# A change to a kernel

A Trainium2 kernel in Tile. Each change is traced through the code before it is run; then its result is given, and at the end why.

## The inputs

The reference program's inputs, by name, type and shape:

~~~text
L0_attn_x: float32 [4, 1024, 128]
L0_attn_W_in: float32 [128, 512]
L0_attn_conv_w: float32 [256, 4]
L0_attn_conv_b: float32 [256]
L0_attn_W_xproj: float32 [256, 40]
L0_attn_W_dt: float32 [8, 256]
L0_attn_b_dt: float32 [256]
L0_attn_A_log: float32 [256, 16]
L0_attn_D: float32 [256]
L0_attn_W_out: float32 [256, 128]
L0_ffn_wg: float32 [128, 8]
L0_ffn_w1: float32 [8, 128, 512]
L0_ffn_b1: float32 [8, 512]
L0_ffn_w2: float32 [8, 512, 128]
L0_ffn_b2: float32 [8, 128]
L1_attn_Wq: float32 [128, 128]
L1_attn_Wk: float32 [128, 128]
L1_attn_Wv: float32 [128, 128]
L1_attn_Wo: float32 [128, 128]
L1_attn_Wf1: float32 [128, 8]
L1_attn_Wf2: float32 [8, 128]
L1_attn_Wg1: float32 [128, 8]
L1_attn_Wg2: float32 [8, 128]
L1_attn_norm_weight: float32 [128]
L1_ffn_phi_w: float32 [2048, 128]
L1_ffn_phi_b: float32 [2048]
L1_ffn_expert_w: float32 [64, 128, 128]
L1_ffn_expert_b: float32 [64, 128]
~~~

## The kernel

This version passes the check below. Parts that the changes do not touch are left out, as marked.

~~~python
from contextlib import ExitStack
import concourse.bass as bass
import concourse.tile as tile
from concourse import mybir
from concourse._compat import with_exitstack
from concourse.masks import make_identity, make_upper_triangular
F32 = mybir.dt.float32
I32 = mybir.dt.int32
AF = mybir.ActivationFunctionType
ALU = mybir.AluOpType
AX = mybir.AxisListType
PSUM = bass.MemoryType.PSUM
DRAM = bass.MemoryType.DRAM
P = 128
B, S, D = 4, 1024, 128
T = B * S
NT = T // P
EPS = 1e-5
E, K, H, CAP = 8, 2, 512, 1024
NHC = H // P
NSLOT = E * CAP
NSB = NSLOT // P
DI, DS, DC, DR = 256, 16, 4, 8
NC = DI // P
NE, PS = 64, 32
NS = NE * PS
NSC = NS // P
NH, HD = 16, 8
COLS = {}
# ... lines 30 to 42 left out
NCOLS = _n
@with_exitstack
def macaron_kernel(ctx: ExitStack, tc: tile.TileContext, a: dict, out: bass.AP):
    nc = tc.nc
    const = ctx.enter_context(tc.tile_pool(name="const", bufs=1))
    small = ctx.enter_context(tc.tile_pool(name="small", bufs=2))
    dram = ctx.enter_context(tc.tile_pool(name="dram", bufs=1, space=DRAM))
    x = const.tile([P, NT, D], F32, name="x")
# ... lines 51 to 53 left out
    def load(name, shape, pool=const):
        t = pool.tile(shape, F32, name=name, tag=name)
        nc.scalar.dma_start(out=t, in_=a[name])
        return t
    cols = load("cols", [P, NCOLS])
    wg = load("wg", [D, E])
    ident = const.tile([P, P], F32, name="ident")
    make_identity(nc, ident)
    eps_t = const.tile([P, 1], F32, name="eps_t")
    nc.gpsimd.memset(eps_t, EPS)
    def ln_stats():
        mv = small.tile([P, NT, 2], F32, name="mv")
        for j in range(NT):
            st = small.tile([P, 6], F32, name="st", bufs=4)
            nc.vector.bn_stats(st, x[:, j, :])
            nc.vector.bn_aggr(mv[:, j, :], st)
        rstd = small.tile([P, NT], F32, name="rstd")
        nc.scalar.activation(rstd, mv[:, :, 1], AF.Sqrt, bias=eps_t)
        nc.vector.reciprocal(rstd, rstd)
        return mv, rstd
    def ln_apply(dst, j, mv, rstd):
        nc.vector.tensor_scalar(
            dst, x[:, j, :], mv[:, j, 0:1], rstd[:, j : j + 1], ALU.subtract, ALU.mult
        )
    def moe_layer(w1, w2, b2, tag):
        xn_d = dram.tile([T, D], F32, name=f"xn_d{tag}")
        eo_d = dram.tile([NSLOT, D], F32, name=f"eo_d{tag}")
        mv, rstd = ln_stats()
        with ExitStack() as s:
            rp = s.enter_context(tc.tile_pool(name=f"route{tag}", bufs=1))
            idx = rp.tile([P, NSB], I32, name="idx")
            slot_i = rp.tile([P, K, NT], I32, name="slot_i")
            gate = rp.tile([P, K, NT], F32, name="gate")
            with ExitStack() as s1:
                tp = s1.enter_context(tc.tile_pool(name=f"rtmp{tag}", bufs=1))
                wk = s1.enter_context(tc.tile_pool(name=f"rwork{tag}", bufs=3))
                ps = s1.enter_context(tc.tile_pool(name=f"rps{tag}", bufs=2, space=PSUM))
                ps1 = s1.enter_context(tc.tile_pool(name=f"rps1{tag}", bufs=1, space=PSUM))
                tri = tp.tile([P, P], F32, name="tri")
                make_upper_triangular(nc, tri, val=1.0, diag=False)
                ones = tp.tile([P, P], F32, name="ones")
                nc.gpsimd.memset(ones, 1.0)
                iota = tp.tile([P, P], F32, name="iota")
# ... lines 97 to 100 left out
                tok = tp.tile([P, NT], F32, name="tok")
# ... lines 102 to 105 left out
                rev = tp.tile([P, E], F32, name="rev")
# ... lines 107 to 110 left out
                keep = tp.tile([P, E, K * NT], F32, name="keep")
                nc.gpsimd.memset(keep, 1.0)
                nc.gpsimd.memset(keep[:, :, 0:1], 0.0)
                lg = ps1.tile([P, NT, E], F32, name="lg")
                xn_v = xn_d.rearrange("(j p) d -> p j d", p=P)
                for j in range(0, NT, 4):
                    xn = wk.tile([P, 4, D], F32, name="xn")
                    pt = ps.tile([P, 4, P], F32, name="pt")
# ... lines 119 to 122 left out
                    xT = wk.tile([P, 4, P], F32, name="xT")
# ... lines 124 to 128 left out
                sc = tp.tile([P, NT, E], F32, name="sc")
                m = tp.tile([P, K, NT], F32, name="m")
                t1 = tp.tile([P, NT], F32, name="t1")
# ... lines 132 to 142 left out
                mask = tp.tile([P, E, K, NT], F32, name="mask")
                ei = tp.tile([P, K, NT], F32, name="ei")
                eq = tp.tile([P, NT, E], F32, name="eq")
# ... lines 146 to 165 left out
                pre = ps1.tile([P, E * K * NT], F32, name="pre")
                nc.tensor.matmul(pre, tri, mask_f, start=True, stop=True)
                tot_p = ps1.tile([P, E * K * NT], F32, name="tot_p")
                nc.tensor.matmul(tot_p, ones, mask_f, start=True, stop=True)
                tot = tp.tile([P, E * K * NT], F32, name="tot")
                nc.scalar.copy(tot, tot_p)
                pos = tp.tile([P, E * K * NT], F32, name="pos")
# ... lines 173 to 178 left out
                loc = tp.tile([P, K * NT], F32, name="loc")
# ... lines 180 to 182 left out
                valid = tp.tile([P, K * NT], F32, name="valid")
                nc.vector.tensor_scalar(valid, loc, float(CAP), None, ALU.is_lt)
                nc.vector.tensor_scalar(loc, loc, float(CAP - 1), None, ALU.min)
                slot = tp.tile([P, K * NT], F32, name="slot")
# ... lines 187 to 191 left out
                t2 = tp.tile([P, NT], F32, name="t2")
# ... lines 193 to 200 left out
                sd = tp.tile([P, K * NT], F32, name="sd")
# ... lines 202 to 205 left out
                sd_i = tp.tile([P, K * NT], I32, name="sd_i")
                nc.vector.tensor_copy(sd_i, sd)
                hl_i = tp.tile([P, 2, K * NT], I32, name="hl_i")
# ... lines 209 to 214 left out
                hl = tp.tile([P, 2, K * NT], F32, name="hl")
                nc.vector.tensor_copy(hl, hl_i)
                inv = ps1.tile([P, NSB], F32, name="inv")
                for c in range(K * NT):
                    lo = wk.tile([P, P], F32, name="lo")
# ... lines 220 to 222 left out
                    hi = wk.tile([P, NSB], F32, name="hi")
# ... lines 224 to 231 left out
            with ExitStack() as s1:
                gp = s1.enter_context(tc.tile_pool(name=f"gath{tag}", bufs=8))
                wk = s1.enter_context(tc.tile_pool(name=f"ework{tag}", bufs=2))
                ps = s1.enter_context(tc.tile_pool(name=f"eps{tag}", bufs=2, space=PSUM))
                psh = s1.enter_context(tc.tile_pool(name=f"epsh{tag}", bufs=3, space=PSUM))
                eo_v = eo_d.rearrange("(c p) d -> p c d", p=P)
                for blk in range(NSB // 4):
                    e = blk * 4 * P // CAP
                    pt = ps.tile([P, 4, P], F32, name="pt")
                    for i in range(4):
                        c = blk * 4 + i
                        g = gp.tile([P, D], F32, name="g")
# ... lines 244 to 252 left out
                    dT = wk.tile([P, 4 * P], F32, name="dT")
                    nc.vector.tensor_copy(dT, pt.rearrange("p i q -> p (i q)"))
                    hT = wk.tile([P, NHC, 4 * P], F32, name="hT")
                    for hc in range(NHC):
                        ph = psh.tile([P, 4 * P], F32, name="ph")
# ... lines 258 to 264 left out
                    po = ps.tile([P, 4, D], F32, name="po")
# ... lines 266 to 274 left out
                    eo = wk.tile([P, 4, D], F32, name="eo", bufs=3)
# ... lines 276 to 279 left out
                for j in range(NT):
                    for k in range(K):
                        g = gp.tile([P, D], F32, name="r")
# ... lines 283 to 294 left out
    def mamba_layer():
        mv, rstd = ln_stats()
        with ExitStack() as s:
            wp = s.enter_context(tc.tile_pool(name="mw", bufs=1))
            bp = s.enter_context(tc.tile_pool(name="mb", bufs=1))
            wk = s.enter_context(tc.tile_pool(name="mwork", bufs=2))
            ps = s.enter_context(tc.tile_pool(name="mps", bufs=2, space=PSUM))
            psb = s.enter_context(tc.tile_pool(name="mpsb", bufs=2, space=PSUM))
            psy = s.enter_context(tc.tile_pool(name="mpsy", bufs=1, space=PSUM))
# ... lines 304 to 306 left out
            w_out = load("w_out", [P, NC, D], wp)
            def col(name, c):
                i = COLS[name].start + c
                return cols[:, i : i + 1]
            A = wp.tile([P, NC * DS], F32, name="A")
            nc.scalar.activation(A, cols[:, COLS["A_log"]], AF.Exp)
            nc.vector.tensor_scalar(A, A, -1.0, None, ALU.mult)
            for b in range(B):
                xT = bp.tile([P, S], F32, name="xT")
                for j in range(0, S // P, 4):
                    pt = ps.tile([P, 4, P], F32, name="pt", tag="mm")
                    for i in range(4):
                        xn = wk.tile([P, D], F32, name="xn", bufs=4)
# ... lines 320 to 324 left out
                up = bp.tile([P, NC, DC - 1 + S], F32, name="up")
                nc.gpsimd.memset(up[:, :, 0 : DC - 1], 0.0)
                zs = bp.tile([P, NC, S], F32, name="zs")
                uc = bp.tile([P, NC, S], F32, name="uc")
                for q in range(2 * NC):
                    c = q % NC
                    for h in range(2):
                        pu = ps.tile([P, 512], F32, name="pu", tag="mm")
# ... lines 333 to 354 left out
                dt = bp.tile([DR, S], F32, name="dt")
                Bm = bp.tile([DS, S], F32, name="Bm")
                Cm = bp.tile([DS, S], F32, name="Cm")
                for h in range(2):
                    hs = slice(h * 512, (h + 1) * 512)
                    for dst, o, n in ((dt, 0, DR), (Bm, DR, DS), (Cm, DR + DS, DS)):
                        pp = ps.tile([P, 512], F32, name="pp", tag="mm")
                        for c in range(NC):
                            nc.tensor.matmul(
                                pp[:n, :], w_x[:, c, o : o + n], uc[:, c, hs],
                                start=(c == 0), stop=(c == NC - 1),
                            )
                        nc.scalar.copy(dst[:, hs], pp[:n, :])
                delta = bp.tile([P, NC, S], F32, name="delta")
                du = bp.tile([P, NC, S], F32, name="du")
                vs, es, ws, ls = [], [], [], []
                for c in range(NC):
                    v = wk.tile([P, S], F32, name="v", tag="dA", bufs=3)
                    e = wk.tile([P, S], F32, name="e", tag="dBu")
                    for h in range(2):
                        hs = slice(h * 512, (h + 1) * 512)
                        pd = ps.tile([P, 512], F32, name="pd", tag="mm")
                        nc.tensor.matmul(
                            pd, w_dt[:, c * P : (c + 1) * P], dt[:, hs],
                            start=True, stop=True,
                        )
                        nc.scalar.activation(
                            v[:, hs], pd, AF.Identity, bias=col("b_dt", c)
                        )
                        nc.scalar.activation(e[:, hs], pd, AF.Abs, bias=col("b_dt", c))
                    vs.append(v)
                    es.append(e)
                for c in range(NC):
                    nc.scalar.activation(es[c], es[c], AF.Exp, scale=-1.0)
                for c in range(NC):
                    w = wk.tile([P, S], F32, name="w", tag="h", bufs=3)
                    nc.vector.tensor_scalar(w, es[c], 1.0, None, ALU.add)
                    l = wk.tile([P, S], F32, name="l", tag="hc")
                    nc.scalar.activation(l, w, AF.Ln)
                    nc.vector.scalar_tensor_tensor(
                        w, w, -1.0, es[c], ALU.add, ALU.subtract
                    )
                    ws.append(w)
                    ls.append(l)
                for c in range(NC):
                    nc.scalar.activation(es[c], ls[c], AF.Exp, scale=-1.0)
                    nc.vector.tensor_tensor(ws[c], ws[c], es[c], ALU.mult)
                    nc.vector.tensor_tensor(ls[c], ls[c], ws[c], ALU.subtract)
                    nc.vector.scalar_tensor_tensor(
                        delta[:, c, :], vs[c], 0.0, ls[c], ALU.max, ALU.add
                    )
                    nc.vector.tensor_tensor(
                        du[:, c, :], delta[:, c, :], uc[:, c, :], ALU.mult
                    )
                py = psy.tile([P, NC, S], F32, name="py")
                for n in range(DS):
                    bcs = []
                    for src, nm in ((Bm, "Bs"), (Cm, "Cs")):
                        t = wk.tile([P, S], F32, name=nm)
                        for h in range(2):
                            hs = slice(h * 512, (h + 1) * 512)
                            pb = psb.tile([P, 512], F32, name="pb")
                            nc.tensor.matmul(
                                pb, ident[:DS, n : n + 1].to_broadcast([DS, P]),
                                src[:, hs], start=True, stop=True,
                            )
                            nc.scalar.copy(t[:, hs], pb)
                        bcs.append(t)
                    Bs, Cs = bcs
                    for c in range(NC):
                        dA = wk.tile([P, S], F32, name="dA", tag="dA", bufs=3)
                        nc.scalar.activation(
                            dA, delta[:, c, :], AF.Exp,
                            scale=A[:, c * DS + n : c * DS + n + 1],
                        )
                        dBu = wk.tile([P, S], F32, name="dBu", tag="dBu")
                        nc.vector.tensor_tensor(dBu, du[:, c, :], Bs, ALU.mult)
                        hst = wk.tile([P, S], F32, name="hst", tag="h", bufs=3)
                        nc.vector.tensor_tensor_scan(
                            hst, dA, dBu, 0.0, ALU.mult, ALU.add
                        )
                        hc = wk.tile([P, S], F32, name="hc", tag="hc")
                        nc.gpsimd.tensor_tensor(hc, hst, Cs, ALU.mult)
                        for h in range(2):
                            hs = slice(h * 512, (h + 1) * 512)
                            nc.tensor.matmul(
                                py[:, c, hs], ident, hc[:, hs],
                                start=(n == 0), stop=(n == DS - 1),
                            )
                for c in range(NC):
                    nc.vector.scalar_tensor_tensor(
                        uc[:, c, :], uc[:, c, :], col("D", c), py[:, c, :],
                        ALU.mult, ALU.add,
                    )
                    nc.vector.tensor_tensor(
                        zs[:, c, :], zs[:, c, :], uc[:, c, :], ALU.mult
                    )
                for j in range(0, S // P, 4):
                    po = ps.tile([P, 4, D], F32, name="po", tag="mm")
                    for i in range(4):
                        ts = slice((j + i) * P, (j + i + 1) * P)
                        for c in range(NC):
                            nc.tensor.matmul(
                                po[:, i, :], zs[:, c, ts], w_out[:, c, :],
                                start=(c == 0), stop=(c == NC - 1),
                            )
                    jj = b * (S // P) + j
                    nc.vector.tensor_tensor(
                        x[:, jj : jj + 4, :], x[:, jj : jj + 4, :], po, ALU.add
                    )
    def soft_layer(phiT, phib, ew, eb, tag, last=False):
        mv, rstd = ln_stats()
        with ExitStack() as s:
            sp = s.enter_context(tc.tile_pool(name=f"soft{tag}", bufs=1))
            xT = sp.tile([P, T], F32, name="xT")
            yt = sp.tile([P, NSC, D], F32, name="yt")
            smod = sp.tile([P, 4, PS], F32, name="smod")
            sm0 = sp.tile([P, PS], F32, name="sm0")
            nc.vector.tensor_reduce(
                sm0, ident.rearrange("p (g s) -> p s g", s=PS), AX.X, ALU.add
            )
            nc.vector.tensor_copy(smod, sm0.unsqueeze(1).to_broadcast([P, 4, PS]))
            with ExitStack() as s1:
                mp = s1.enter_context(tc.tile_pool(name=f"smid{tag}", bufs=1))
                xs = mp.tile([P, NS], F32, name="xs")
                with ExitStack() as s2:
                    d1 = s2.enter_context(tc.tile_pool(name=f"sd{tag}", bufs=2))
                    xnp = s2.enter_context(tc.tile_pool(name=f"sxn{tag}", bufs=3))
                    psx = s2.enter_context(
                        tc.tile_pool(name=f"spsx{tag}", bufs=1, space=PSUM)
                    )
                    ps = s2.enter_context(
                        tc.tile_pool(name=f"sps{tag}", bufs=2, space=PSUM)
                    )
                    px = psx.tile([P, NS], F32, name="px")
                    HS = NS // 2
                    NG = HS // PS
                    for j0 in range(0, NT, 4):
                        xn = xnp.tile([P, 4, D], F32, name="xn")
                        pt = ps.tile([P, HS], F32, name="pt", tag="l")
                        for i in range(4):
                            ln_apply(xn[:, i, :], j0 + i, mv, rstd)
                            nc.tensor.transpose(
                                pt[:, i * P : (i + 1) * P], xn[:, i, :], ident
                            )
                        nc.scalar.copy(xT[:, j0 * P : (j0 + 4) * P], pt[:, : 4 * P])
                        for i in range(4):
                            j = j0 + i
                            for hf in range(2):
                                l = ps.tile([P, HS], F32, name="l", tag="l")
                                for q in range(2):
                                    o = hf * HS + q * 512
                                    lq = l[:, q * 512 : (q + 1) * 512]
                                    nc.tensor.matmul(
                                        lq, xT[:, j * P : (j + 1) * P],
                                        phiT[:, o : o + 512], start=True, stop=False,
                                    )
                                    nc.tensor.matmul(
                                        lq, ident[:, 0:1].to_broadcast([P, P]),
                                        phib[:, o : o + 512], start=False, stop=True,
                                    )
                                l3 = l.rearrange("p (n s) -> p n s", s=PS)
                                mx = d1.tile([P, NG], F32, name="mx")
                                nc.vector.tensor_reduce(mx, l3, AX.X, ALU.max)
                                ex = d1.tile([P, NG, PS], F32, name="ex")
                                bc = [P, NG, PS]
                                nc.vector.tensor_tensor(
                                    ex, l3, mx.unsqueeze(2).to_broadcast(bc), ALU.subtract
                                )
                                nc.scalar.activation(ex, ex, AF.Exp)
                                sm = d1.tile([P, NG], F32, name="sm")
                                nc.vector.tensor_reduce(sm, ex, AX.X, ALU.add)
                                nc.vector.reciprocal(sm, sm)
                                dm = d1.tile([P, NG, PS], F32, name="dm")
                                nc.gpsimd.tensor_tensor(
                                    dm, ex, sm.unsqueeze(2).to_broadcast(bc), ALU.mult
                                )
                                dmf = dm.rearrange("p n s -> p (n s)")
                                for q in range(2):
                                    o = hf * HS + q * 512
                                    nc.tensor.matmul(
                                        px[:, o : o + 512], xn[:, i, :],
                                        dmf[:, q * 512 : (q + 1) * 512],
                                        start=(j == 0), stop=(j == NT - 1),
                                    )
                    for q in range(4):
                        qs = slice(q * 512, (q + 1) * 512)
                        nc.vector.tensor_scalar(
                            xs[:, qs], px[:, qs], -33000.0, 65000.0, ALU.max, ALU.min
                        )
                ps = s1.enter_context(tc.tile_pool(name=f"smps{tag}", bufs=2, space=PSUM))
                xt = mp.tile([P, NSC, D], F32, name="xt")
                smv = mp.tile([P, NSC, 2], F32, name="smv")
                for c in range(0, NSC, 4):
                    pt = ps.tile([P, 4, P], F32, name="pt")
                    for i in range(4):
                        nc.tensor.transpose(
                            pt[:, i, :], xs[:, (c + i) * P : (c + i + 1) * P], ident
                        )
                    nc.scalar.copy(xt[:, c : c + 4, :], pt)
                    for i in range(4):
                        st = small.tile([P, 6], F32, name="st", bufs=4)
                        nc.vector.bn_stats(st, xt[:, c + i, :])
                        nc.vector.bn_aggr(smv[:, c + i, :], st)
                srs = mp.tile([P, NSC], F32, name="srs")
                nc.scalar.activation(srs, smv[:, :, 1], AF.Sqrt, bias=eps_t)
                nc.vector.reciprocal(srs, srs)
                for c in range(0, NSC, 4):
                    pt = ps.tile([P, 4, P], F32, name="pt")
# ... lines 564 to 570 left out
                    for i in range(4):
                        nc.tensor.transpose(pt[:, i, :], xt[:, c + i, :], ident)
                    xq = mp.tile([P, 4 * P], F32, name="xq", bufs=2)
                    nc.vector.tensor_copy(xq, pt.rearrange("p i q -> p (i q)"))
                    pe = ps.tile([P, 4, D], F32, name="pe")
                    for i in range(4):
                        for g in range(4):
                            o = i * P + g * PS
                            nc.tensor.matmul(
                                pe[g * PS : (g + 1) * PS, i, :], xq[:, o : o + PS],
                                ew[:, (c + i) * 4 + g, :], start=True, stop=True,
                            )
                    nc.vector.tensor_tensor(
                        yt[:, c : c + 4, :], pe, eb[:, c : c + 4, :], ALU.add
                    )
            with ExitStack() as s1:
                lp = s1.enter_context(tc.tile_pool(name=f"sl{tag}", bufs=2))
                wk = s1.enter_context(tc.tile_pool(name=f"swk{tag}", bufs=2))
                psl = s1.enter_context(tc.tile_pool(name=f"spl{tag}", bufs=3, space=PSUM))
                psm = s1.enter_context(tc.tile_pool(name=f"spm{tag}", bufs=3, space=PSUM))
                psy = s1.enter_context(tc.tile_pool(name=f"spy{tag}", bufs=2, space=PSUM))
                TB = 512
                out_v = out.rearrange("b (j p) d -> p (b j) d", p=P)
                for t in range(T // TB):
                    L = lp.tile([P, NSC, TB], F32, name="L")
                    for c in range(NSC):
                        pl = psl.tile([P, TB], F32, name="pl")
                        nc.tensor.matmul(
                            pl, phiT[:, c * P : (c + 1) * P], xT[:, t * TB : (t + 1) * TB],
                            start=True, stop=True,
                        )
                        i = COLS["phi_b"].start + c
                        nc.scalar.activation(
                            L[:, c, :], pl, AF.Identity, bias=cols[:, i : i + 1]
                        )
                    mx = wk.tile([P, TB], F32, name="mx")
# ... lines 607 to 609 left out
                    pt = psm.tile([P, 4, P], F32, name="pt", tag="m")
                    for i in range(4):
                        nc.tensor.transpose(pt[:, i, :], mx[:, i * P : (i + 1) * P], ident)
                    m4 = wk.tile([P, 4, PS], F32, name="m4")
                    nc.vector.tensor_reduce(
                        m4, pt.rearrange("p i (g s) -> p i s g", s=PS), AX.X, ALU.max
                    )
                    mr = wk.tile([P, 4, 4, PS], F32, name="mr")
                    nc.vector.tensor_copy(
                        mr, m4.unsqueeze(2).to_broadcast([P, 4, 4, PS])
                    )
                    pm = psm.tile([P, TB], F32, name="pm", tag="m")
                    for i in range(4):
                        nc.tensor.matmul(
                            pm[:, i * P : (i + 1) * P],
                            mr[:, i, :, :].rearrange("p g s -> p (g s)"),
                            ident, start=True, stop=True,
                        )
                    mb = wk.tile([P, TB], F32, name="mb")
                    nc.scalar.copy(mb, pm)
                    for c in range(0, NSC, 4):
                        L4 = L[:, c : c + 4, :]
                        nc.gpsimd.tensor_tensor(
                            L4, L4, mb.unsqueeze(1).to_broadcast([P, 4, TB]), ALU.subtract
                        )
                        nc.scalar.activation(L4, L4, AF.Exp)
                    dn = wk.tile([P, TB], F32, name="dn")
                    nc.vector.tensor_reduce(
                        dn, L.rearrange("p c t -> p t c"), AX.X, ALU.add
                    )
                    pd = psm.tile([P, TB], F32, name="pd", tag="m")
                    nc.tensor.matmul(
                        pd, smod.rearrange("p g s -> p (g s)"), dn, start=True, stop=True
                    )
                    rd = wk.tile([P, TB], F32, name="rd")
                    nc.vector.reciprocal(rd, pd)
                    py = psy.tile([P, TB], F32, name="py")
                    for c in range(0, NSC, 4):
                        L4 = L[:, c : c + 4, :]
                        nc.vector.tensor_tensor(
                            L4, L4, rd.unsqueeze(1).to_broadcast([P, 4, TB]), ALU.mult
                        )
                        for i in range(4):
                            nc.tensor.matmul(
                                py, yt[:, c + i, :], L[:, c + i, :],
                                start=(c + i == 0), stop=(c + i == NSC - 1),
                            )
                    yT = wk.tile([P, TB], F32, name="yT")
                    nc.scalar.copy(yT, py)
                    po = psm.tile([P, 4, P], F32, name="po", tag="m")
                    for i in range(4):
                        nc.tensor.transpose(po[:, i, :], yT[:, i * P : (i + 1) * P], ident)
                    x4 = x[:, t * 4 : t * 4 + 4, :]
                    nc.vector.scalar_tensor_tensor(
                        x4, po, 0.5, x4, ALU.mult, ALU.add
                    )
                    if last:
                        nc.sync.dma_start(out=out_v[:, t * 4 : t * 4 + 4, :], in_=x4)
    def gla_layer():
        mv, rstd = ln_stats()
        with ExitStack() as s:
            wp = s.enter_context(tc.tile_pool(name="gw", bufs=1))
            bp = s.enter_context(tc.tile_pool(name="gb", bufs=2))
            wk = s.enter_context(tc.tile_pool(name="gwork", bufs=2))
            ps = s.enter_context(tc.tile_pool(name="gps", bufs=2, space=PSUM))
            psv = s.enter_context(tc.tile_pool(name="gpsv", bufs=2, space=PSUM))
            pso = s.enter_context(tc.tile_pool(name="gpso", bufs=2, space=PSUM))
            wqkvo = load("wqkvo", [D, 4, D], wp)
            wfg1 = load("wfg1", [D, 2, HD], wp)
            wfg2 = load("wfg2", [HD, 2, D], wp)
            wvb = wp.tile([D, HD, NH, HD], F32, name="wvb")
            wv = wqkvo[:, 2, :].rearrange("e (h v) -> e h v", v=HD)
            for v in range(HD):
                nc.gpsimd.tensor_copy(
                    wvb[:, v, :, :], wv[:, :, v : v + 1].to_broadcast([D, NH, HD])
                )
            blk = wp.tile([P, NH, HD], F32, name="blk")
            nc.gpsimd.memset(blk, 1.0)
            nc.gpsimd.affine_select(
                out=blk, in_=blk, pattern=[[-HD, NH], [0, HD]],
                compare_op=ALU.is_ge, fill=0.0, base=0, channel_multiplier=1,
            )
            nc.gpsimd.affine_select(
                out=blk, in_=blk, pattern=[[HD, NH], [0, HD]],
                compare_op=ALU.is_ge, fill=0.0, base=HD - 1, channel_multiplier=-1,
            )
            sel = wp.tile([P, HD, NH, HD], F32, name="sel")
            nc.gpsimd.memset(sel, 0.0)
            for v in range(HD):
                nc.gpsimd.tensor_copy(sel[:, v, :, v : v + 1], blk[:, :, v : v + 1])
            nw = cols[:, COLS["norm_w"]]
            for b in range(B):
                xT = bp.tile([P, S], F32, name="xT")
                for j in range(0, S // P, 4):
                    pt = ps.tile([P, 4, P], F32, name="pt", tag="mm")
                    for i in range(4):
                        xn = wk.tile([P, D], F32, name="xn", bufs=4)
                        ln_apply(xn, b * (S // P) + j + i, mv, rstd)
                        nc.tensor.transpose(pt[:, i, :], xn, ident)
                    nc.scalar.copy(
                        xT[:, j * P : (j + 4) * P], pt.rearrange("p i q -> p (i q)")
                    )
                qk = bp.tile([P, 2, S], F32, name="qk")
                fg = bp.tile([P, 2, S], F32, name="fg")
                for h in range(2):
                    hs = slice(h * 512, (h + 1) * 512)
                    for i in range(2):
                        pq = ps.tile([P, 512], F32, name="pq", tag="mm")
                        nc.tensor.matmul(
                            pq, wqkvo[:, i, :], xT[:, hs], start=True, stop=True
                        )
                        sg = wk.tile([P, 512], F32, name="sg")
                        nc.scalar.activation(sg, pq, AF.Sigmoid)
                        nc.vector.tensor_tensor(qk[:, i, hs], pq, sg, ALU.mult)
                    for i in range(2):
                        p1 = ps.tile([P, 512], F32, name="p1", tag="mm")
                        nc.tensor.matmul(
                            p1[:HD, :], wfg1[:, i, :], xT[:, hs], start=True, stop=True
                        )
                        lr = wk.tile([HD, 512], F32, name="lr")
                        nc.scalar.copy(lr, p1[:HD, :])
                        p2 = ps.tile([P, 512], F32, name="p2", tag="mm")
                        nc.tensor.matmul(p2, wfg2[:, i, :], lr, start=True, stop=True)
                        nc.scalar.activation(fg[:, i, hs], p2, AF.Sigmoid)
                po = pso.tile([P, S], F32, name="po")
                for v in range(HD):
                    kv = wk.tile([P, S], F32, name="kv")
                    for h in range(2):
                        hs = slice(h * 512, (h + 1) * 512)
                        pv = psv.tile([P, 512], F32, name="pv")
                        nc.tensor.matmul(
                            pv, wvb[:, v, :, :].rearrange("e h k -> e (h k)"), xT[:, hs],
                            start=True, stop=True,
                        )
                        nc.vector.tensor_tensor(kv[:, hs], pv, qk[:, 1, hs], ALU.mult)
                    st = wk.tile([P, S], F32, name="st")
                    nc.vector.tensor_tensor_scan(
                        st, fg[:, 0, :], kv, 0.0, ALU.mult, ALU.add
                    )
                    qs = wk.tile([P, S], F32, name="qs")
                    nc.gpsimd.tensor_tensor(qs, st, qk[:, 0, :], ALU.mult)
                    for h in range(2):
                        hs = slice(h * 512, (h + 1) * 512)
                        nc.tensor.matmul(
                            po[:, hs], sel[:, v, :, :].rearrange("p h w -> p (h w)"),
                            qs[:, hs], start=(v == 0), stop=(v == HD - 1),
                        )
                for h in range(2):
                    hs = slice(h * 512, (h + 1) * 512)
                    og = wk.tile([P, 512], F32, name="og")
                    nc.vector.scalar_tensor_tensor(
                        og, po[:, hs], HD ** -0.5, fg[:, 1, hs], ALU.mult, ALU.mult
                    )
                    sq = wk.tile([P, 512], F32, name="sq")
                    nc.scalar.activation(sq, og, AF.Square)
                    pm = ps.tile([P, 512], F32, name="pm", tag="mm")
                    nc.tensor.matmul(
                        pm, blk.rearrange("p h v -> p (h v)"), sq, start=True, stop=True
                    )
                    rn = wk.tile([P, 512], F32, name="rn")
                    nc.scalar.activation(rn, pm, AF.Sqrt, bias=eps_t, scale=1.0 / HD)
                    nc.vector.reciprocal(rn, rn)
                    nc.vector.scalar_tensor_tensor(
                        og, og, nw, rn, ALU.mult, ALU.mult
                    )
                    py = ps.tile([P, 4, D], F32, name="py", tag="mm")
                    for i in range(4):
                        nc.tensor.matmul(
                            py[:, i, :], og[:, i * P : (i + 1) * P], wqkvo[:, 3, :],
                            start=True, stop=True,
                        )
                    jj = b * (S // P) + h * 4
                    nc.vector.tensor_tensor(
                        x[:, jj : jj + 4, :], x[:, jj : jj + 4, :], py, ALU.add
                    )
    wst = ExitStack()
    wpool = wst.enter_context(tc.tile_pool(name="moew", bufs=1))
    w1 = load("w1", [D, E, H], wpool)
    w2 = load("w2", [P, E, NHC, D], wpool)
    b2 = wpool.tile([P, E, D], F32, name="b2")
# ... lines 790 to 794 left out
    spool = ctx.enter_context(tc.tile_pool(name="softw", bufs=1, side="right"))
    phiT = load("phiT", [D, NS], spool)
    phib = spool.tile([P, NS], F32, name="phib")
    nc.scalar.dma_start(out=phib, in_=a["phib"].partition_broadcast(P))
    ew = load("ew", [D, NE, D], spool)
    eb = spool.tile([P, NSC, D], F32, name="eb")
# ... lines 801 to 808 left out
    gla_layer()
    soft_layer(phiT, phib, ew, eb, "b", last=True)
def kernel(**inputs):
    import numpy as np
# ... lines 813 to 815 left out
    ac = np.ascontiguousarray
    def per_partition(v):
        v = v.reshape((-1, P) + v.shape[1:])
        return np.moveaxis(v, 1, 0).reshape(P, -1)
# ... lines 820 to 829 left out
    arrays = {
# ... lines 831 to 843 left out
        "eb": i["L1_ffn_expert_b"].reshape(NSC, 4, D).transpose(1, 0, 2).reshape(4, -1),
        "wqkvo": np.stack(
            [i["L1_attn_W" + n] for n in ("q", "k", "v", "o")], axis=1
        ),
        "wfg1": np.stack([i["L1_attn_Wf1"], i["L1_attn_Wg1"]], axis=1),
        "wfg2": np.stack([i["L1_attn_Wf2"], i["L1_attn_Wg2"]], axis=1),
    }
    arrays = {f"in_{n}": ac(v) for n, v in arrays.items()}
    nc = bacc.Bacc("TRN2", target_bir_lowering=False, num_devices=1)
    args = {
        n[3:]: nc.dram_tensor(
# ... lines 855 to 858 left out
    out = nc.dram_tensor("out", (B, S, D), F32, kind="ExternalOutput").ap()
# ... lines 860 to 864 left out
~~~

## The check

Each version is built for the chip and then run in the instruction-level simulator with its race detector on. The run must end, and the outputs must be finite and agree with the reference within bounds. A version can fail by a data race, a semaphore race, a deadlock, NaN or inf, wrong values, a read of memory that it has not written, or a refusal by the build. The simulator fills memory that was never written with NaN and refuses most reads of bytes that still belong to an earlier tile. Tile gives a tile its slot at its first write; tiles of one tag take their slots in the order in which the code first writes them, while other ready work may be reordered; a deadlock over slots is found when the kernel is built. The race detector takes semaphore waits and drains, with what follows from them, as order. Queue order serves between TensorE's matmuls and transposes, except in the row-tile case below; on another engine it does not order a compute instruction's write after an earlier compute instruction's read, whatever the distance. It also counts as data races, when nothing orders them, two engines on one PSUM bank and 32-partition quadrant, reads included; two matmuls from different row tiles of one tiling mode into one bank and quadrant; and two Pool instructions in which different Q7 cores both read or both write the same 16 partitions, the cores being counted from each operand's start partition. A wait on an engine's compute instruction covers its earlier compute instructions. Most reads of SBUF or PSUM bytes last written under another tensor's name are refused, padding included.

## Change 1, to the kernel above

~~~diff
--- before.py
+++ after.py
@@ -667,13 +667,16 @@
                         nc.sync.dma_start(out=out_v[:, t * 4 : t * 4 + 4, :], in_=x4)
     def gla_layer():
         mv, rstd = ln_stats()
+        nmr = small.tile([P, NT], F32, name="nmr")
+        nc.vector.scalar_tensor_tensor(nmr, mv[:, :, 0], -1.0, rstd, ALU.mult, ALU.mult)
         with ExitStack() as s:
             wp = s.enter_context(tc.tile_pool(name="gw", bufs=1))
             bp = s.enter_context(tc.tile_pool(name="gb", bufs=2))
-            wk = s.enter_context(tc.tile_pool(name="gwork", bufs=2))
+            wk = s.enter_context(tc.tile_pool(name="gwork", bufs=3))
             ps = s.enter_context(tc.tile_pool(name="gps", bufs=2, space=PSUM))
             psv = s.enter_context(tc.tile_pool(name="gpsv", bufs=2, space=PSUM))
-            pso = s.enter_context(tc.tile_pool(name="gpso", bufs=2, space=PSUM))
+            psf = s.enter_context(tc.tile_pool(name="gpsf", bufs=1, space=PSUM))
+            pso = s.enter_context(tc.tile_pool(name="gpso", bufs=1, space=PSUM))
             wqkvo = load("wqkvo", [D, 4, D], wp)
             wfg1 = load("wfg1", [D, 2, HD], wp)
             wfg2 = load("wfg2", [HD, 2, D], wp)
@@ -697,20 +700,41 @@
             nc.gpsimd.memset(sel, 0.0)
             for v in range(HD):
                 nc.gpsimd.tensor_copy(sel[:, v, :, v : v + 1], blk[:, :, v : v + 1])
+            hsel = wp.tile([P, 4, 32], F32, name="hsel")
+            nc.gpsimd.memset(hsel, 0.0)
+            nc.gpsimd.tensor_copy(
+                hsel[:, :, :NH], blk[:, :, 0].unsqueeze(1).to_broadcast([P, 4, NH])
+            )
+            hq = wp.tile([P, 4, 4, 32], F32, name="hq")
+            nc.gpsimd.memset(hq, 0.0)
+            hback = wp.tile([P, 4, P], F32, name="hback")
+            ph = ps.tile([P, 4, P], F32, name="ph", tag="mm")
+            for i in range(4):
+                nc.gpsimd.tensor_copy(hq[:, i, i, :NH], blk[:, :, 0])
+                nc.tensor.transpose(
+                    ph[:, i, :], hq[:, i, :, :].rearrange("p q h -> p (q h)"), ident
+                )
+            nc.scalar.copy(hback, ph)
             nw = cols[:, COLS["norm_w"]]
-            for b in range(B):
+            def prologue(b, r):
                 xT = bp.tile([P, S], F32, name="xT")
                 for j in range(0, S // P, 4):
                     pt = ps.tile([P, 4, P], F32, name="pt", tag="mm")
                     for i in range(4):
+                        g = b * (S // P) + j + i
                         xn = wk.tile([P, D], F32, name="xn", bufs=4)
-                        ln_apply(xn, b * (S // P) + j + i, mv, rstd)
+                        nc.scalar.activation(
+                            xn, x[:, g, :], AF.Identity, bias=nmr[:, g : g + 1],
+                            scale=rstd[:, g : g + 1],
+                        )
                         nc.tensor.transpose(pt[:, i, :], xn, ident)
                     nc.scalar.copy(
                         xT[:, j * P : (j + 4) * P], pt.rearrange("p i q -> p (i q)")
                     )
+                yield
                 qk = bp.tile([P, 2, S], F32, name="qk")
-                fg = bp.tile([P, 2, S], F32, name="fg")
+                og_g = bp.tile([P, S], F32, name="og_g")
+                lf = bp.tile([HD, S], F32, name="lf")
                 for h in range(2):
                     hs = slice(h * 512, (h + 1) * 512)
                     for i in range(2):
@@ -721,16 +745,75 @@
                         sg = wk.tile([P, 512], F32, name="sg")
                         nc.scalar.activation(sg, pq, AF.Sigmoid)
                         nc.vector.tensor_tensor(qk[:, i, hs], pq, sg, ALU.mult)
+                    yield
+                for h in range(2):
+                    hs = slice(h * 512, (h + 1) * 512)
                     for i in range(2):
                         p1 = ps.tile([P, 512], F32, name="p1", tag="mm")
                         nc.tensor.matmul(
                             p1[:HD, :], wfg1[:, i, :], xT[:, hs], start=True, stop=True
                         )
+                        if i == 0:
+                            nc.scalar.copy(lf[:, hs], p1[:HD, :])
+                            continue
                         lr = wk.tile([HD, 512], F32, name="lr")
                         nc.scalar.copy(lr, p1[:HD, :])
                         p2 = ps.tile([P, 512], F32, name="p2", tag="mm")
-                        nc.tensor.matmul(p2, wfg2[:, i, :], lr, start=True, stop=True)
-                        nc.scalar.activation(fg[:, i, hs], p2, AF.Sigmoid)
+                        nc.tensor.matmul(p2, wfg2[:, 1, :], lr, start=True, stop=True)
+                        nc.scalar.activation(og_g[:, hs], p2, AF.Sigmoid)
+                    yield
+                r.update(xT=xT, qk=qk, og_g=og_g, lf=lf)
+                yield
+            def epilogue(b, po, og_g):
+                for h in range(2):
+                    hs = slice(h * 512, (h + 1) * 512)
+                    og = wk.tile([P, 512], F32, name="og")
+                    nc.vector.scalar_tensor_tensor(
+                        og, po[:, hs], HD ** -0.5, og_g[:, hs], ALU.mult, ALU.mult
+                    )
+                    sq = wk.tile([P, 512], F32, name="sq")
+                    nc.scalar.activation(sq, og, AF.Square)
+                    pm = ps.tile([P, P], F32, name="pm", tag="mm")
+                    for i in range(4):
+                        nc.tensor.matmul(
+                            pm[i * 32 : (i + 1) * 32, :], hsel[:, i, :],
+                            sq[:, i * P : (i + 1) * P], start=True, stop=True,
+                        )
+                    rn = wk.tile([P, P], F32, name="rn")
+                    nc.scalar.activation(rn, pm, AF.Sqrt, bias=eps_t, scale=1.0 / HD)
+                    nc.vector.reciprocal(rn, rn)
+                    pr = ps.tile([P, 512], F32, name="pr", tag="mm")
+                    for i in range(4):
+                        nc.tensor.matmul(
+                            pr[:, i * P : (i + 1) * P], hback[:, i, :], rn,
+                            start=True, stop=True,
+                        )
+                    nc.vector.scalar_tensor_tensor(
+                        og, og, nw, pr, ALU.mult, ALU.mult
+                    )
+                    py = ps.tile([P, 4, D], F32, name="py", tag="mm")
+                    for i in range(4):
+                        nc.tensor.matmul(
+                            py[:, i, :], og[:, i * P : (i + 1) * P], wqkvo[:, 3, :],
+                            start=True, stop=True,
+                        )
+                    jj = b * (S // P) + h * 4
+                    nc.vector.tensor_tensor(
+                        x[:, jj : jj + 4, :], x[:, jj : jj + 4, :], py, ALU.add
+                    )
+            cur = {}
+            for _ in prologue(0, cur):
+                pass
+            for b in range(B):
+                xT, qk, og_g, lf = (cur[k] for k in ("xT", "qk", "og_g", "lf"))
+                cur = {}
+                gen = prologue(b + 1, cur) if b + 1 < B else iter(())
+                fg = psf.tile([P, S], F32, name="fg")
+                for h in range(2):
+                    hs = slice(h * 512, (h + 1) * 512)
+                    p2 = ps.tile([P, 512], F32, name="p2", tag="mm")
+                    nc.tensor.matmul(p2, wfg2[:, 0, :], lf[:, hs], start=True, stop=True)
+                    nc.scalar.activation(fg[:, hs], p2, AF.Sigmoid)
                 po = pso.tile([P, S], F32, name="po")
                 for v in range(HD):
                     kv = wk.tile([P, S], F32, name="kv")
@@ -743,9 +826,7 @@
                         )
                         nc.vector.tensor_tensor(kv[:, hs], pv, qk[:, 1, hs], ALU.mult)
                     st = wk.tile([P, S], F32, name="st")
-                    nc.vector.tensor_tensor_scan(
-                        st, fg[:, 0, :], kv, 0.0, ALU.mult, ALU.add
-                    )
+                    nc.vector.tensor_tensor_scan(st, fg, kv, 0.0, ALU.mult, ALU.add)
                     qs = wk.tile([P, S], F32, name="qs")
                     nc.gpsimd.tensor_tensor(qs, st, qk[:, 0, :], ALU.mult)
                     for h in range(2):
@@ -754,34 +835,8 @@
                             po[:, hs], sel[:, v, :, :].rearrange("p h w -> p (h w)"),
                             qs[:, hs], start=(v == 0), stop=(v == HD - 1),
                         )
-                for h in range(2):
-                    hs = slice(h * 512, (h + 1) * 512)
-                    og = wk.tile([P, 512], F32, name="og")
-                    nc.vector.scalar_tensor_tensor(
-                        og, po[:, hs], HD ** -0.5, fg[:, 1, hs], ALU.mult, ALU.mult
-                    )
-                    sq = wk.tile([P, 512], F32, name="sq")
-                    nc.scalar.activation(sq, og, AF.Square)
-                    pm = ps.tile([P, 512], F32, name="pm", tag="mm")
-                    nc.tensor.matmul(
-                        pm, blk.rearrange("p h v -> p (h v)"), sq, start=True, stop=True
-                    )
-                    rn = wk.tile([P, 512], F32, name="rn")
-                    nc.scalar.activation(rn, pm, AF.Sqrt, bias=eps_t, scale=1.0 / HD)
-                    nc.vector.reciprocal(rn, rn)
-                    nc.vector.scalar_tensor_tensor(
-                        og, og, nw, rn, ALU.mult, ALU.mult
-                    )
-                    py = ps.tile([P, 4, D], F32, name="py", tag="mm")
-                    for i in range(4):
-                        nc.tensor.matmul(
-                            py[:, i, :], og[:, i * P : (i + 1) * P], wqkvo[:, 3, :],
-                            start=True, stop=True,
-                        )
-                    jj = b * (S // P) + h * 4
-                    nc.vector.tensor_tensor(
-                        x[:, jj : jj + 4, :], x[:, jj : jj + 4, :], py, ALU.add
-                    )
+                    next(gen, None)
+                epilogue(b, po, og_g)
     wst = ExitStack()
     wpool = wst.enter_context(tc.tile_pool(name="moew", bufs=1))
     w1 = load("w1", [D, E, H], wpool)
~~~

### Trace

1. The hunks, in order.
- Hunk 1: adds `nmr` [128, 32] in `small`; `gwork` goes from 2 to 3 bufs; new PSUM pool `gpsf` (1 buf); `gpso` goes from 2 bufs to 1.
- Hunk 2: adds constants `hsel`, `hq`, `hback` and PSUM tile `ph` (tag "mm"); the batch head becomes generator `prologue`; layer norm moves to a ScalarE activation; `fg` in `bp` is replaced by `og_g` and `lf`.
- Hunk 3: splits the gate matmuls; adds `epilogue` with `pm` [128, 128], `pr` [128, 512]; the main loop computes `fg` [128, 1024] in PSUM.
- Hunk 4: the scan reads `fg` from PSUM.
- Hunk 5: removes the old tail; adds `next(gen, None)` per `v` and the call to `epilogue`.

2. PSUM space. Tag "mm": largest tile 512 fp32 = 1 bank, 2 bufs, 2 banks. `pv`: 2 banks. `fg`: 4096 bytes, 2 banks. `po`: 2 banks. The total is 8 banks = 16384 bytes per partition, exactly the 8 × 2 KiB available, as it was before (2 + 2 + 4).

3. SBUF space, bytes per partition.
- `wk` per buf: `sg`, `lr`, `og`, `sq` 2048 each, `rn` 512, `kv`, `st`, `qs` 4096 each: 20992; times 3 is 62976; `xn` adds 4 × 512, giving 65024. Before: 22528 × 2 + 2048 = 47104.
- `bp` per buf: 4096 + 8192 + 4096 + 4096 = 20480, unchanged from 4096 + 8192 + 8192; 40960 for two.
- `wp`: 2048 + 64 + 1024 + 4096 + 512 + 4096 = 11840, plus new 512 + 2048 + 2048: 16448.
- Resident: `x` 16384; `softw` 8192 + 8192 + 32768 + 8192 = 57344; `ident`, `cols`, `small` a few KiB.
- The sum is 196160 plus those, about 195 KiB, against the roughly 208 KiB usable that the Trainium skill's "SBUF — State Buffer" gives. Can `moew` (49152+ bytes) be open as well? Its closing line is left out (partly left out: kernel). With it the old version would hold 173632 + 53248 = 226880 bytes, over the limit, so the passing code already has it closed.

4. Layer norm. `nmr = (mean × -1) × rstd`; the activation gives `x × rstd + nmr = (x - mean) × rstd`. Both pointer operands are fp32 [128, 1] in SBUF. Does the prologue of b+1 read rows an epilogue changes? Prologue 1 reads g = 8..15, epilogue 0 writes jj = 0..7; prologue 3 reads 24..31, epilogue 2 writes 16..23. The ranges are disjoint.

5. Generator count. Yields: one after `xT`, two in the `qk` loop, two in the gate loop, one after `r.update`: 6. The `v` loop calls `next` 8 times; the sixth (v = 5) runs `r.update`, the seventh exhausts the generator, the eighth returns None. `cur = {}` is rebound before `prologue(b + 1, cur)` takes it, so trip b+1 unpacks the filled dict. For b = 3, `iter(())` yields nothing.

6. Slots.
- `bp` tags have 2 bufs: `xT`, `qk`, `og_g` of batch b and b+1 live together. `xT` of b+1, written at v = 0 of trip b, needs the slot of b-1, whose last reader is the `pv` matmul at v = 7 of trip b-1. `og_g` of b+1 (v = 3) needs b-1's slot, last read in `epilogue(b-1)`. Both are earlier in code.
- `fg` (1 buf) of b+1 waits for the v = 7 scan of b; `po` (1 buf) waits for the `og` read at h = 1 of `epilogue(b)`. Those reads need only earlier work.
- "mm": each tile is consumed before the second later one is written: `pm` by the Sqrt, `pr` by the multiply into `og`, `py` by the add; `p1` by a copy before `p2`. No tile of the tag is held across a yield, so no cycle forms.

7. Constants. `blk[p, h, :]` is 1 where `p - 8h >= 0` and `7 - p + 8h >= 0`, so for h = p // 8. `hsel[p, i, h] = blk[p, h, 0]` for h < 16, zero for 16..31 from the memset. `hq[p, i, q, h]` is nonzero only at q = i. The transpose gives `hback[32q + h, i, p]`, 1 where q = i and h = p // 8. All four blocks of `ph` are written before `nc.scalar.copy(hback, ph)`. Is there a Pool cross-core race? Every new GpSimd operand starts at partition 0 over 128 partitions, so core k keeps to its own 16.

8. Epilogue values. `pm[32i + h, t]` = sum over p of `hsel[p, i, h] × sq[p, 128i + t]`, the head's sum of squares for token 128i + t. Rows 16..31 of each quadrant are written as 0, since M = 32; all of `pm` is written. There `rn` = 1/sqrt(1e-5) ≈ 316, finite, and multiplied by zero rows of `hback`. `pr[p, 128i + t] = rn[32i + p//8, t]`, which equals the old `rn[p, 128i + t]`. Sqrt and reciprocal are the same functions on the same sums.

9. The four `pm` matmuls into one bank. Do they count as different row tiles? All operands start at partition 0 with K = 128, one row tile; the outputs start at 0, 32, 64, 96, four column tiles in four quadrants. The Trainium skill's "PSUM — Partial Sum Buffer" allows different column tiles in one bank, and each start clears bits only in its written quadrants. Each group is `start=True, stop=True`, so nothing accumulates. The four `pr` matmuls likewise clear bits only and leave earlier columns' data intact.

10. `fg` in PSUM. ScalarE writes fp32, a legal PSUM write: h = 0 fills bank one of the tile, h = 1 bank two, so all 1024 columns are written before the scan. It reads `p2` from a different tile, hence a different bank. The scan has one PSUM tensor input (`fg`) and one SBUF input (`kv`); the same page limits VectorE to one, and "Advanced Engine Details and Errata" says trn2 can read several banks in one instruction. Can ScalarE and VectorE meet on a bank? The scan reads the bytes of both activations, so Tile makes it wait for them; the next `fg` write waits for the slot's release. In `epilogue`, `og, po, og_g` and `og, nw, pr` each carry one PSUM input.

11. Gate values. `lf[:, hs]` holds `wfg1[:, 0]` × `xT` on 8 partitions, both halves written by v = 4; `wfg2[:, 0, :]` × `lf` with K = 8 at partition 0 is the old i = 0 path. `og_g` is the old `fg[:, 1, :]`. The `continue` skips only the inner trip, and the `yield` sits outside it. The removed tail held no explicit waits; each of its instructions reappears in `epilogue`.

12. Weighing. Space fits: PSUM exactly, SBUF with about 13 KiB spare on the printed tiles. Slots form no cycle and values match the old formulas. The riskiest new access is the scan's read of `fg` across two PSUM banks, closed by `nc.scalar.activation(fg[:, hs], p2, AF.Sigmoid)` covering both halves ahead of it. A build refusal over space is the largest remaining risk. The version is expected to pass.

Verdict before the run: it passes the check (chance of passing: 80 in 100).

### Result

The version passed the check. It also gave the right result on a Trainium2 chip.

## Why change 1 passed

A near version failed with a data race:

~~~text
PsumBankConflict: PSUM bank conflict (core 0): PE WRITE(pr_9694) and the earlier PE WRITE(pr_9694) both use PSUM bank 1, partitions 0-31, and nothing orders them: the earlier instruction is PE instruction #2687 and engine PE is only synchronized with PE instructions through #2684. PSUM collision: two Tensor Engine matmuls from different row tiles (stationary operands at SBUF partitions 0 and 32, tiling mode 32x128) write the same PSUM bank quadrant (partitions 0-127 and 0-127) without ordering. The PE array runs different row tiles of one tiling mode concurrently; on trn2 this is NRT error 1004 (PSUM_COLLISION) at 4 or more fp32 columns per matmul and silently wrong sums at 1-2 columns.
[cut]
~~~

From that version to this one:

~~~diff
--- before.py
+++ after.py
@@ -706,7 +706,13 @@
                 hsel[:, :, :NH], blk[:, :, 0].unsqueeze(1).to_broadcast([P, 4, NH])
             )
-            hback = wp.tile([P, P], F32, name="hback")
-            ph = ps.tile([P, P], F32, name="ph", tag="mm")
-            nc.tensor.transpose(ph, hsel.rearrange("p q h -> p (q h)"), ident)
+            hq = wp.tile([P, 4, 4, 32], F32, name="hq")
+            nc.gpsimd.memset(hq, 0.0)
+            hback = wp.tile([P, 4, P], F32, name="hback")
+            ph = ps.tile([P, 4, P], F32, name="ph", tag="mm")
+            for i in range(4):
+                nc.gpsimd.tensor_copy(hq[:, i, i, :NH], blk[:, :, 0])
+                nc.tensor.transpose(
+                    ph[:, i, :], hq[:, i, :, :].rearrange("p q h -> p (q h)"), ident
+                )
             nc.scalar.copy(hback, ph)
             nw = cols[:, COLS["norm_w"]]
@@ -780,6 +786,6 @@
                     for i in range(4):
                         nc.tensor.matmul(
-                            pr[:, i * P : (i + 1) * P], hback[i * 32 : (i + 1) * 32, :],
-                            rn[i * 32 : (i + 1) * 32, :], start=True, stop=True,
+                            pr[:, i * P : (i + 1) * P], hback[:, i, :], rn,
+                            start=True, stop=True,
                         )
                     nc.vector.scalar_tensor_tensor(
~~~

The tightest place is the four matmuls into `pr`, a [128, 512] fp32 tile that fills one PSUM bank. TensorE's queue order does not separate matmuls from different row tiles of one tiling mode on one bank and quadrant. The message states this rule, and the Trainium skill's "PSUM — Partial Sum Buffer" agrees with it.

The near version passed `hback[i * 32 : (i + 1) * 32, :]` and `rn[i * 32 : (i + 1) * 32, :]`. The operands start at partitions 0, 32, 64 and 96 with K = 32, so there are four row tiles, each writing partitions 0-127 of that bank. The message names two writes of `pr_9694` with stationary operands at partitions 0 and 32 in mode 32x128, the trips i = 0 and i = 1. Each writes 128 columns, above the 4 at which the message gives error 1004.

This version passes `hback[:, i, :], rn`: both start at partition 0 with K = 128, one row tile, so queue order serves. The selection moves into the data. `nc.gpsimd.memset(hq, 0.0)` and the copy into `hq[:, i, i, :NH]` leave `hback[:, i, :]` nonzero only in partitions 32i to 32i + 15. The zero rows multiply finite values of `rn`, so the sum picks `rn[32i + p//8, t]`.

The trace in hindsight. Step 3's figure for `moew` is false: the printed `w1`, `w2` and `b2` take 16384 + 16384 + 4096 = 36864 bytes per partition, not 53248. The old version with `moew` open would hold 173632 + 36864 = 210496 bytes, below about 208 KiB before the small resident tiles, so that sum does not show that `moew` was closed. With this version's 196160 bytes it would be 233024, over the limit, so the pass of this version shows it. Step 11's sentence that each instruction of the old tail reappears is also too strong: the matmul of `blk` with `sq` is replaced by the `hsel` and `hback` matmuls, as step 8 itself traces. Steps 7 and 8 derived `hback` and `pr` correctly, and step 9 cleared the `pm` matmuls as one row tile in four quadrants. For `pr`, step 9 tested only the written-bits and never the row tile, which is where the near version broke; step 12 ranked the `fg` scan as riskiest instead. Step 3 rested on left-out lines: the closing of `moew`, inferred from that wrong sum, and the size of `cols`. The result settles the space doubt and the two-bank read of `fg`.

To carry over. When several matmuls write column blocks of one PSUM bank and quadrant, check the start partition of each one's operands: slices at 0, 32, 64 and 96 are different row tiles and, in one tiling mode with nothing ordering them, collide, while full 128-partition operands with zero-masked weights stay in one row tile.
